# A change to a kernel

A Trainium2 kernel in raw Bass. Each change is traced through the code before it is run; then its result is given, and at the end why.

## The inputs

The reference program's inputs, by name, type and shape:

~~~text
L0_attn_hidden_states: float32 [4, 512, 512]
L0_attn_w_q_down: float32 [512, 192]
L0_attn_w_q_up_nope: float32 [192, 4096]
L0_attn_w_q_up_rope: float32 [192, 2048]
L0_attn_w_kv_down: float32 [512, 64]
L0_attn_w_k_rope: float32 [512, 64]
L0_attn_w_uk: float32 [4096, 64]
L0_attn_w_uv: float32 [4096, 64]
L0_attn_w_out: float32 [4096, 512]
L0_ffn_W_base: float32 [512, 512]
L0_ffn_b_base: float32 [512]
L0_ffn_lora_A: float32 [16, 8, 512]
L0_ffn_lora_B: float32 [16, 512, 8]
L0_ffn_router_W: float32 [16, 512]
L0_ffn_router_b: float32 [16]
L0_ffn_domain_prior: float32 [16]
L0_ffn_active: int32 [4]
~~~

## The kernel

This version passes the check below. Parts that the changes do not touch are left out, as marked.

~~~python
from contextlib import ExitStack
import numpy as np
import concourse.bass as bass
from concourse import mybir
F32 = mybir.dt.float32
F32R = mybir.dt.float32r
BF16 = mybir.dt.bfloat16
I32 = mybir.dt.int32
ALU = mybir.AluOpType
ACT = mybir.ActivationFunctionType
AX = mybir.AxisListType.X
P = 128
NB, S, D = 4, 512, 512
ST = S // P
# ... lines 15 to 29 left out
FIRST, DOWN = ST, 2 * ST
# ... lines 31 to 74 left out
def build(nc, hidden, w_q_down, w_q_up_nope, w_q_up_rope, w_kv_down, w_k_rope, w_uk, w_uv, w_out,
          W_base, b_base, lora_A, lora_B, router_W, router_b, domain_prior, active,
          rope_cos, rope_sin, rope_cosT, rope_sinT, out):
    with ExitStack() as ctx:
# ... lines 79 to 83 left out
        def place(name, shape, dt, at=None):
            size = int(np.prod(shape[1:])) * mybir.dt.size(dt)
            size = (size + 31) // 32 * 32
            where = cursor if at is None else at
            t = nc.alloc_sbuf_tensor_at(name, list(shape), dt, offset=where[0])
            where[0] += size
            assert where[0] <= sbuf_end, (name, where[0] - sbuf_end)
            return t
        wb_hi = place("wb_hi", [P, KC, WB], F32R)
        wb_lo = place("wb_lo", [P, KC, WB], F32R)
        lora_up = place("lora_up", [P, D], F32R)
        wd_hi = place("wd_hi", [P, KC, DC], F32R)
        wd_lo = place("wd_lo", [P, KC, DC], F32R)
        wq1_hi = place("wq1_hi", [P, H, HD], F32R)
        wq1_lo = place("wq1_lo", [P, H, HD], F32R)
        wq2 = place("wq2", [P, H, HD], F32R)
        x_sb = place("x_sb", [P, ST, D], F32)
        cq_hi = place("cq_hi", [P, 2, S], F32R)
        cq_lo = place("cq_lo", [P, 2, S], F32R)
        kT_hi = place("kT_hi", [P, S], F32R)
        kT_lo = place("kT_lo", [P, S], F32R)
        ckv = place("ckv", [P, ST, KVL], F32)
        cos_sb = place("cos_sb", [P, ST, HALF], F32)
        sin_sb = place("sin_sb", [P, ST, 2, HALF], F32)
        ident = place("ident", [P, P], F32)
        mask = place("mask", [P, S], F32)
        small = place("small", [P, 60], F32)
        def columns(at, n):
            return small[:, at:at + n]
        prior_row, three_halves, minus_one = columns(9, 4), columns(0, 1), columns(1, 1)
        logit, neg_logit_max, logit_exp, logit_sum = columns(13, 4), columns(17, 1), columns(18, 4), columns(22, 1)
        inv_logit_sum, alpha = columns(23, 1), columns(24, 4)
        neg_max = columns(28, 2 * RING).rearrange("p (r m) -> p r m", m=2)
        row_sum = columns(36, 2 * RING).rearrange("p (r m) -> p r m", m=2)
        inv_sum = columns(44, 2 * RING).rearrange("p (r m) -> p r m", m=2)
        ones, eps, minus_half = columns(52, 2), columns(54, 1), columns(55, 1)
        wait_slots = small[0:1, 56:60]
        region_a = [cursor[0]]
        wo_hi = place("wo_hi", [P, PAIRS, D], F32R)
        wo_lo = place("wo_lo", [P, PAIRS, D], F32R)
        region_b0 = cursor[0]
        nope_a = place("nope_a", [P, H, DN], F32, region_a)
        nope_b = place("nope_b", [64, H, DN], F32, region_a)
        rope_a = place("rope_a", [P, H, DR], F32, region_a)
        rope_bb = place("rope_bb", [P, H, DR], F32, region_a)
        uk_sb = place("uk_sb", [P, H, KVL], F32, region_a)
        nopeT_a = [place(f"nopeT_a{i}", [P, 4, P], F32, region_a) for i in range(2)]
        nopeT_b = [place(f"nopeT_b{i}", [P, 4, 64], F32, region_a) for i in range(2)]
        assert region_a[0] <= region_b0
        rb = [region_b0]
        xn = [place(f"xn{i}", [P, D], F32, rb) for i in range(2)]
        base_staging = [rb[0]]
        xT_hi = [place(f"xT_hi{i}", [P, KC, P], F32R, rb) for i in range(2)]
        xT_lo = [place(f"xT_lo{i}", [P, KC, P], F32R, rb) for i in range(2)]
        za = [place(f"za{i}", [P, 2, 64], F32, rb) for i in range(2)]
        zT_hi = [place(f"zT_hi{i}", [P, P], F32R, rb) for i in range(2)]
        zT_lo = [place(f"zT_lo{i}", [P, P], F32R, rb) for i in range(2)]
        down = [place(f"down{i}", [P, 3, P], F32, rb) for i in range(2)]
        k_sin = place("k_sin", [P, 2, HALF], F32, rb)
        wbase_nat = place("wbase_nat", [P, KC, D], F32, base_staging)
        lora_nat = place("lora_nat", [NZ + NE, D], F32, rb)
        up_nat = place("up_nat", [P, KC, P], F32, rb)
        up_b = place("up_b", [P, KC, NE, R], F32, rb)
        down_nat = place("down_nat", [P, KC, DC], F32, rb)
        active_sb = place("active_sb", [1, NE], I32, rb)
        gate_row = place("gate_row", [1, 2 * NE], F32, rb)
        prior_raw = place("prior_raw", [P, NE], F32, rb)
        bias_nat = place("bias_nat", [P, KC], F32, rb)
        after_staging = rb[0]
        rb = [region_b0]
# ... lines 154 to 194 left out
        ident_set, mask_set, up_zeroed, consts_set = sem("ident_set"), sem("mask_set"), sem("up_zeroed"), sem("consts_set")
# ... lines 196 to 206 left out
        stats_set = sem("stats_set")
# ... lines 208 to 213 left out
        x_moved = [sem(f"x_moved{i}") for i in range(2)]
        var_set, eps_added, rough_set = sem("var_set"), sem("eps_added"), sem("rough_set")
# ... lines 216 to 218 left out
        z_ps, logit_set, max_set, logit_exp_set = sem("z_ps"), sem("logit_set"), sem("max_set"), sem("logit_exp_set")
# ... lines 220 to 234 left out
        GROUPS_0, GROUPS = 3, 2 + ST
        ORDER = (FIRST, FIRST + 1, FIRST + 2, FIRST + 3, DOWN, 0, DOWN + 1, 1, DOWN + 2, DOWN + 3, 2, 3)
        ORDER_BANKS = (XZ[1], Y[1], Y[0], XZ[1], Y[1], Y[0], XZ[1], Y[1], XZ[1], Y[0], Y[1], Y[0])
        LAST_ORDER = tuple(range(ST))
        MIXED = len(ORDER)
        def alone(b):
            return b in (-1, NB - 1)
        def place_of(b, s):
            return s if alone(b) else ORDER.index(s)
# ... lines 244 to 249 left out
        def banks_of(b, s):
            if not alone(b):
                return ORDER_BANKS[ORDER.index(s)]
# ... lines 253 to 298 left out
        with nc.Block() as block:
            @block.sync
            def _(sp):
# ... lines 302 to 305 left out
                def move(b, t):
                    sp.wait_ge(x_out[t], 16 * (b + 1))
                    sp.dma_start(x_sb[:, t, :], x_next[t][:]).then_inc(x_moved[t // 2], 16)
# ... lines 309 to 376 left out
                for i in range(2):
                    sp.wait_ge(x_moved[i], 32 * (NB - 1) + 1)
# ... lines 379 to 381 left out
            def _(pool):
# ... lines 383 to 389 left out
                def rough_deviations(group, s, n):
                    pool.wait_ge(var_set, group + 1)
# ... lines 392 to 396 left out
                def down_deviations(b, s):
                    d, at = 4 * b + s - DOWN, slice(s, s + 1)
                    group = GROUPS_0 + GROUPS * b + (1, 3, 4, 5)[s - DOWN]
# ... lines 400 to 408 left out
                    nc.gpsimd.tensor_tensor(newton[:, at], newton[:, at], three_halves, ALU.add).then_inc(down_newton_set, 1)
# ... lines 410 to 413 left out
                def q_sum(m, head, par, cols=slice(0, S)):
                    pool.wait_ge(q_rot_set, m + 1)
                    q, turned = q_sums[par][64:P, head, cols], q_turned[par][64:P, head, cols]
                    nc.gpsimd.tensor_tensor(q, q, turned, ALU.add).then_inc(q_sum_set, 1)
                    pool.wait_ge(q_sum_set, m + 1)
                def qT_low(m, head, par, cols=slice(0, S)):
                    pool.wait_ge(qT_hi_set, m + 1)
                    nc.gpsimd.tensor_tensor(qT_lo[par][:, head, cols], q_sums[par][:, head, cols],
                                            f32(qT_hi[par][:, head, cols]), ALU.subtract).then_inc(qT_lo_set, 1)
                def first_queries(b):
                    pool.wait_ge(down_shift_set, 4 * (b + 1))
                    m = q_index(b + 1, 0, 0)
                    for head in range(2):
                        q_sum(m + head, head, 0)
                        qT_low(m + head, head, 0)
                        if head == 0:
                            pool.wait_ge(qT_lo_set, m + 1)
                def opening_queries():
                    for j, (head, cols) in enumerate(FIRST_PARTS):
                        if j:
                            before, where = FIRST_PARTS[j - 1]
                            qT_low(j - 1, before, 0, where)
                            pool.wait_ge(qT_lo_set, j)
                        q_sum(j, head, 0, cols)
                    qT_low(3, 1, 0, LATE)
                def opening():
                    pool.memset(ident[:], 0.0).then_inc(ident_set, 1)
                    pool.memset(mask[:], 0.0).then_inc(ident_set, 1)
                    pool.memset(up_nat[:], 0.0).then_inc(up_zeroed, 1)
                    pool.memset(ones, 1.0)
                    pool.memset(eps, EPS_LN)
                    pool.memset(minus_half, -0.5)
                    pool.memset(minus_one, -1.0).then_inc(x_moved[0], 1)
                    pool.memset(wait_slots, 0.0).then_inc(x_moved[1], 1)
                    pool.memset(three_halves, 1.5).then_inc(consts_set, 1)
                    pool.memset(cosT[0:64, :], 1.0).then_inc(turns_one, 1)
                    pool.wait_ge(ident_set, 2)
                    pool.affine_select(out=ident[:], in_=ident[:], compare_op=ALU.not_equal, fill=1.0, base=0,
                                       pattern=[[-1, P]], channel_multiplier=1).then_inc(ident_set, 1)
                    pool.affine_select(out=mask[:, S - P:S], in_=mask[:, S - P:S], compare_op=ALU.is_ge, fill=MASKED,
                                       base=0, pattern=[[-1, P]], channel_multiplier=1).then_inc(mask_set, 1)
                    pool.wait_ge(consts_set, 1)
                    pool.wait_ge(ident_set, 3)
                    z_constants()
                    rough_deviations(0, FIRST, 1)
                    rough_deviations(1, FIRST + 1, ST - 1)
                    pool.wait_ge(rope_hi_set, 1)
                    nc.gpsimd.tensor_tensor(wq2[64:P, :, KVL:HD], rope_bb[64:P, :, :], f32(wq2[64:P, :, KVL:HD]),
                                            ALU.subtract).then_inc(rope_lo_set, 1)
                    pool.wait_ge(rope_hi_set, 2)
                    pool.wait_ge(rope_lo_set, 1)
                    nc.gpsimd.tensor_tensor(wq1_lo[:, :, KVL:HD], rope_a[:], f32(wq1_hi[:, :, KVL:HD]),
                                            ALU.subtract).then_inc(rope_lo_set, 1)
                    pool.wait_ge(down_hi_set, 1)
                    nc.gpsimd.tensor_tensor(wd_lo[:], down_nat[:], f32(wd_hi[:]), ALU.subtract).then_inc(down_lo_set, 1)
                    rough_deviations(2, DOWN, ST)
                    opening_queries()
                def mixed_steps(b):
                    group = GROUPS_0 + GROUPS * b
                    rough_deviations(group, FIRST, ST)
                    pool.wait_ge(pv_done, PAIRS * (b + 1))
                    z_constants()
                    down_deviations(b, DOWN)
                    rough_deviations(group + 2, 0, ST)
                    for t in range(1, ST):
                        down_deviations(b, DOWN + t)
                    first_queries(b)
                def last_steps(b):
                    group = GROUPS_0 + GROUPS * b
# ... lines 483 to 515 left out
            def _(pe):
                def transpose_x(b, s):
                    pe.wait_ge(xn_set, tile_of(b, s) + 1)
                    for c in range(KC):
                        last = nc.tensor.transpose(X[0][:, c * P:(c + 1) * P],
                                                   xn[place_of(b, s) % 2][:, c * P:(c + 1) * P], ident[:])
                    last.then_inc(xT_ps, 1)
# ... lines 523 to 551 left out
                def transpose_z(b, s):
                    pe.wait_ge(za_set, ffn_tile_of(b, s) + 1)
                    nc.tensor.transpose(Z[0][:, 0:P], za[ffn_of(b, s) % 2][:].rearrange("p a z -> p (a z)"),
                                        ident[:]).then_inc(zT_ps, 1)
# ... lines 556 to 565 left out
                def transpose_down(b, s):
                    d = 4 * (b + 1) + s - DOWN
                    pe.wait_ge(down_set, d + 1)
                    pe.wait_ge(k_rot_set, d + 1)
                    for a in range(3):
                        last = nc.tensor.transpose(banks_of(b, s)[:, 1, a * P:(a + 1) * P], down[s % 2][:, a, :], ident[:])
                    last.then_inc(ckT_ps, 1)
# ... lines 573 to 626 left out
                        pe.wait_ge(outw_lo, i - 1)
                    elif i >= PAIRS // 2 + 3:
                        pe.wait_ge(outw_lo, i - 2)
                    bank = outw_bank(i)
                    for h in range(2):
                        last = nc.tensor.matmul(bank[64 * h:64 * h + 64, :], uv_nat[j][:, h, :],
                                                wout_nat[j][:, h, :], start=True, stop=True, tile_position=(0, 64 * h))
                    last.then_inc(outw_ps, 1)
                def opening_queries():
                    pe.wait_ge(ckT_hi, ST - 1)
                    pe.wait_ge(ckT_lo, ST - 1)
                    for j, (head, cols) in enumerate(FIRST_PARTS):
                        if j == 2:
                            transpose_down(-1, STEPS - 1)
                            pe.wait_ge(ckT_hi, ST)
                            pe.wait_ge(ckT_lo, ST)
                        if j >= 2:
                            pe.wait_ge(q_rot_set, j - 1)
                        q_products(j, 0, head, qT_ps[head], cols)
                def opening():
                    transpose_base()
                    transpose_x(-1, FIRST)
                    transpose_lora()
                    pe.wait_ge(turns_one, 1)
                    pe.wait_ge(gate_in, 16 * 2 * NE)
                    nc.tensor.matmul(gate_ps, cosT[0:1, 0:P], gate_row[:], start=True, stop=True).then_inc(gate_spread, 1)
                    pe.wait_ge(lora_lo_set, 1)
                    for s in range(FIRST, DOWN):
                        if s >= FIRST + 2:
                            pe.wait_ge(x_updated, s - FIRST - 1)
# ... lines 657 to 668 stand in the diff
                    pe.wait_ge(nope_in[0], 32)
                    pe.wait_ge(prior_set, 1)
                    transpose_nope(0, 0)
                    transpose_z(-1, DOWN - 1)
                    lora(-1, DOWN - 1)
                    pe.wait_ge(uk_in, 16)
                    pe.wait_ge(zT_hi_set, ST)
                    pe.wait_ge(zT_lo_set, ST)
                    pe.wait_ge(x_updated, ST - 1)
                    for g in range(G4):
                        if g + 1 == G4 // 2:
                            pe.wait_ge(nope_in[1], 32)
                        if g + 1 < G4:
                            transpose_nope(g + 1, (g + 1) % 2)
                        fold_query(g)
                        if g:
                            fold_output(g - 1)
                    fold_output(G4 - 1)
                    transpose_x(-1, DOWN)
                    for i in FOLDS_FIRST:
                        fold_output(i)
                    pe.wait_ge(down_hi_set, 1)
                    pe.wait_ge(down_lo_set, 1)
                    pe.wait_ge(fold_hi, G4)
                    pe.wait_ge(fold_lo, G4)
                    pe.wait_ge(x_updated, ST)
                    for s in range(DOWN, STEPS):
                        if s == DOWN + 1:
                            pe.wait_ge(outw_lo, PAIRS // 2)
                        elif s >= DOWN + 2:
                            pe.wait_ge(ckT_hi, s - DOWN - 1)
                            pe.wait_ge(ckT_lo, s - DOWN - 1)
                        pe.wait_ge(xT_hi_set, s - FIRST + 1)
                        pe.wait_ge(xT_lo_set, s - FIRST + 1)
                        down_products(-1, s, 0)
                        if s > DOWN:
                            transpose_down(-1, s - 1)
                        if s + 1 < STEPS:
                            transpose_x(-1, s + 1)
                        for i in FOLDS[s][0]:
                            fold_output(i)
                        down_products(-1, s, 1)
                        for i in FOLDS[s][1]:
                            fold_output(i)
                    pe.wait_ge(rope_lo_set, 2)
                    opening_queries()
                    pe.wait_ge(outw_hi, PAIRS)
                    pe.wait_ge(outw_lo, PAIRS)
                def steps(b, order):
                    for i, s in enumerate(order):
# ... lines 719 to 728 stand in the diff
                        if i and order[i - 1] < DOWN:
                            lora(b, order[i - 1])
                        if i == MIXED - 2:
                            pe.wait_ge(ckT_hi, 4 * (b + 2))
                            pe.wait_ge(ckT_lo, 4 * (b + 2))
                            q_products(q_index(b + 1, 0, 0), 0, 0, XZ[1][:, 0, :])
                    transpose_z(b, order[-1])
                    lora(b, order[-1])
                def mixed_steps(b):
                    steps(b, ORDER)
                def last_steps(b):
                    transpose_x(b, 0)
                    steps(b, LAST_ORDER)
                def q_products(m, n, head, bank, cols=slice(0, S)):
                    hi, lo, rest = (w[:, 2 * n + head, :]
                                    for w in (wq1_hi, wq1_lo, wq2))
                    parts = ((hi, cq_hi[:, 0, cols]), (lo, cq_hi[:, 0, cols]), (hi, cq_lo[:, 0, cols]),
                             (rest, cq_hi[:, 1, cols]), (rest, cq_lo[:, 1, cols]))
                    for j, (w, c) in enumerate(parts):
                        last = nc.tensor.matmul(bank[:, cols], w, c, start=(j == 0), stop=(j == 4))
                    last.then_inc(q_done, 1)
                def scores(b, g, u):
                    n = 80 * b + BODY * g + u
                    if u % UNITS < 2:
                        pe.wait_ge(qT_lo_set, q_index(b, BODY_PAIRS * g + u // UNITS, u % UNITS) + 1)
                    if known(g, u, 2):
                        pe.wait_ge(prob_set, n - 1)
                    par = (u // UNITS) % 2
                    members = [(c, (i + 1) * P, qT_hi[par][:, h, i * P:(i + 1) * P], qT_lo[par][:, h, i * P:(i + 1) * P])
                               for h, i, c in MEMBERS[u % UNITS]]
# ... lines 759 to 831 left out
                def attend(b):
                    def work(g, u):
# ... lines 834 to 848 left out
                        if output_rows(u) is not None and known(g, u, 3 * UNITS):
# ... lines 850 to 859 left out
            def _(act):
# ... lines 861 to 864 left out
                def z_high(b, s):
                    act.wait_ge(zT_ps, ffn_tile_of(b, s) + 1)
                    nc.scalar.activation(zT_hi[ffn_of(b, s) % 2][:], Z[0][:, 0:P], ACT.Copy).then_inc(zT_hi_set, 1)
                def gate_exponentials(b, s):
                    act.wait_ge(max_set, ffn_tile_of(b, s) + 1)
                    nc.scalar.activation(logit_exp, logit, ACT.Exp, bias=neg_logit_max, scale=1.0,
# ... lines 871 to 878 left out
                def ckT_high(b, s):
                    bank = banks_of(b, s)[:, 1, :]
                    rows = slice((s - DOWN) * P, (s - DOWN + 1) * P)
                    act.wait_ge(ckT_ps, 4 * (b + 1) + s - DOWN + 1)
                    nc.scalar.activation(cq_hi[:, :, rows], bank[:, 0:2 * P].rearrange("p (a q) -> p a q", a=2), ACT.Copy)
                    nc.scalar.activation(kT_hi[:, rows], bank[:, 2 * P:3 * P], ACT.Copy,
                                         scale=SCORE_SCALE).then_inc(ckT_hi, 1)
# ... lines 886 to 897 left out
                def query_hi(g):
                    act.wait_ge(fold_ps, g + 1)
                    nc.scalar.activation(wq1_hi[:, 4 * g:4 * g + 4, 0:KVL],
                                         fold_banks[g % 2][:, 0:256].rearrange("p (h r) -> p h r", h=4), ACT.Copy)
                    nc.scalar.activation(wq2[:, 4 * g:4 * g + 4, 0:KVL],
                                         fold_banks[g % 2][:, 256:512].rearrange("p (h r) -> p h r", h=4),
                                         ACT.Copy).then_inc(fold_hi, 1)
                def output_hi(i):
                    act.wait_ge(outw_ps, i + 1)
                    nc.scalar.activation(wo_hi[:, i, :], outw_bank(i), ACT.Copy).then_inc(outw_hi, 1)
                def opening_queries():
                    ckT_high(-1, STEPS - 1)
                    for j, (head, cols) in enumerate(FIRST_PARTS):
                        qT_high(j, head, 0, cols)
                def opening():
                    act.dma_start(wbase_nat[:], W_base.rearrange("(c p) h -> p c h", p=P)).then_inc(ffn_in, 16)
                    for t in range(ST):
                        act.dma_start(x_sb[:, t, :], hidden[0, t * P:(t + 1) * P, :]).then_inc(x_in[t], 16)
                    act.dma_start(uk_sb[:], w_uk.rearrange("(h d) r -> d h r", d=DN)).then_inc(uk_in, 16)
                    for c in range(KC):
                        base_high(c)
                    act.dma_start(nope_a[:, 0:16, :], w_q_up_nope[0:P, 0:16 * DN]
                                  .rearrange("q (h d) -> q h d", d=DN)).then_inc(nope_in[0], 16)
                    act.dma_start(nope_b[:, 0:16, :], w_q_up_nope[P:QL, 0:16 * DN]
                                  .rearrange("q (h d) -> q h d", d=DN)).then_inc(nope_in[0], 16)
                    xT_high(-1, FIRST)
                    act.wait_ge(loraT_ps, 1)
                    nc.scalar.activation(wb_hi[:, :, OH:W0], weights_ps[1][:, 0:KC * (NZ + NE)]
                                         .rearrange("p (c n) -> p c n", c=KC), ACT.Copy).then_inc(lora_hi_set, 1)
                    act.wait_ge(upT_ps, 1)
# ... lines 928 to 938 stand in the diff
                    nopeTa_copy(0, 0)
                    z_high(-1, DOWN - 1)
                    act.wait_ge(down_in, 48)
                    nc.scalar.activation(wd_hi[:], down_nat[:], ACT.Copy).then_inc(down_hi_set, 1)
                    for g in range(G4):
                        if g + 1 < G4:
                            nopeTa_copy(g + 1, (g + 1) % 2)
                        query_hi(g)
                        if g:
                            output_hi(g - 1)
                    output_hi(G4 - 1)
                    xT_high(-1, DOWN)
                    for i in FOLDS_FIRST:
                        output_hi(i)
                    for s in range(DOWN, STEPS):
                        if s > DOWN:
                            ckT_high(-1, s - 1)
                        if s + 1 < STEPS:
                            xT_high(-1, s + 1)
                        for i in FOLDS[s][0]:
                            output_hi(i)
                        down_copies(-1, s)
                        for i in FOLDS[s][1]:
                            output_hi(i)
                    opening_queries()
                def norm(b, s):
                    i = place_of(b, s)
                    if s >= DOWN:
                        act.wait_ge(down_shift_set, 4 * b + s - DOWN + 1)
                    elif i < FIRST:
                        act.wait_ge(shift_set, 2 * b + (2 if alone(b) and s else 1))
                    else:
                        act.wait_ge(shift_set, 2 * b + 2)
                    if i >= 2:
                        act.wait_ge(xT_ps, tile_of(b, s) - 1)
                    nc.scalar.activation(xn[i % 2][:], x_tile(b, s), ACT.Identity, bias=shift[:, s:s + 1],
                                         scale=rstd[:, s:s + 1]).then_inc(xn_set, 1)
                def steps(b, order):
                    norm(b, order[0])
                    xT_high(b, order[0])
# ... lines 979 to 987 stand in the diff
                            down_copies(b, s)
                def mixed_steps(b):
                    steps(b, ORDER)
                    qT_high(q_index(b + 1, 0, 0), 0, 0)
                    z_high(b, ORDER[-1])
                    qT_high(q_index(b + 1, 0, 1), 1, 0)
                def last_steps(b):
                    steps(b, LAST_ORDER)
                    z_high(b, LAST_ORDER[-1])
                def qT_high(m, head, par, cols=slice(0, S)):
                    act.wait_ge(q_sum_set, m + 1)
                    nc.scalar.activation(qT_hi[par][:, head, cols], q_sums[par][:, head, cols],
                                         ACT.Copy).then_inc(qT_hi_set, 1)
                def oT_high(b, g, p):
                    q = p - 2
                    act.wait_ge(pv_done, 16 * b + BODY_PAIRS * g + q + 1)
                    if q % 2 == 0 and known(g, UNITS * q, 4 * UNITS):
                        act.wait_ge(y_ps, 32 * b + ST * ((BODY_PAIRS // 2) * g + q // 2 - 1))
                    elif q % 2 == 1 and known(g, UNITS * q, 3 * UNITS):
                        act.wait_ge(y_ps, 32 * b + ST * ((BODY_PAIRS // 2) * g + q // 2))
                    nc.scalar.activation(oT_hi[oT_buffer(q)][:], o_ps, ACT.Copy).then_inc(oT_hi_set, 1)
                def attend(b):
                    def work(g, u):
                        k, p = u % UNITS, u // UNITS
                        n1 = BODY_PAIRS * g + p + 1
                        queries = within(g, u, UNITS * LAST_PAIR - 1)
                        if k == 0 and known(g, u, 2 * UNITS):
                            oT_high(b, g, p)
                        if k in (2, 4) and queries:
                            qT_high(q_index(b, n1, k // 2 - 1), k // 2 - 1, (p + 1) % 2)
# ... lines 1018 to 1021 left out
                        if within(g, u, SLOTS - 1):
# ... lines 1023 to 1026 left out
                            for m, (_, i, c) in enumerate(MEMBERS[k]):
                                w = (i + 1) * P
                                last = nc.scalar.activation(prob[u % RING][:, c:c + w], score_ps[u % 2][:, c:c + w],
                                                            ACT.Exp, bias=neg_max[:, u % RING, m:m + 1], scale=-1.0,
# ... lines 1031 to 1042 left out
            def _(dve):
                def row_stats(b, s):
                    if s < DOWN and not alone(b) and s >= FIRST:
                        dve.wait_ge(x_in[s - FIRST], 16 * (b + 2))
                    nc.vector.bn_stats(stats[:, s % ST, :], x_tile(b, s)).then_inc(stats_set, 1)
                def row_moments(s):
                    return nc.vector.bn_aggr(moments[:, s, :], stats[:, s % ST, :])
                def deviations(group, s, n, roughs):
                    at = slice(s, s + n)
                    dve.wait_ge(rough_set, roughs)
                    nc.vector.tensor_tensor(newton[:, at], rough[:, at], rough[:, at], ALU.mult).then_inc(newton_set, 1)
                    dve.wait_ge(newton_set, 3 * group + 1)
                    nc.vector.tensor_tensor(newton[:, at], newton[:, at], var_eps[:, at], ALU.mult).then_inc(newton_set, 1)
                    dve.wait_ge(newton_set, 3 * group + 2)
                    nc.vector.tensor_scalar(newton[:, at], newton[:, at], -0.5, 1.5, ALU.mult, ALU.add).then_inc(newton_set, 1)
                    dve.wait_ge(newton_set, 3 * group + 3)
                    nc.vector.tensor_tensor(rstd[:, at], newton[:, at], rough[:, at], ALU.mult).then_inc(rstd_set, 1)
                    dve.wait_ge(rstd_set, group + 1)
                    if not isinstance(group, int) or group >= 3:
                        nc.vector.scalar_tensor_tensor(out=shift[:, at], in0=moments[:, at, 0], scalar=-1.0, in1=rstd[:, at],
                                                       op0=ALU.mult, op1=ALU.mult).then_inc(shift_set, 1)
# ... lines 1064 to 1080 left out
                def gate_rows(b, s):
# ... lines 1082 to 1085 left out
                    nc.vector.tensor_scalar(alpha, logit_exp, inv_logit_sum, LORA_SCALE,
# ... lines 1087 to 1098 left out
                def z_low(b, s):
                    par = ffn_of(b, s) % 2
                    dve.wait_ge(zT_hi_set, ffn_tile_of(b, s) + 1)
                    nc.vector.tensor_tensor(zT_lo[par][0:64, :], Z[0][0:64, 0:P], f32(zT_hi[par][0:64, :]),
                                            ALU.subtract).then_inc(zT_lo_set, 1)
# ... lines 1104 to 1119 left out
                def ckT_low(b, s):
                    bank = banks_of(b, s)[:, 1, :]
                    rows = slice((s - DOWN) * P, (s - DOWN + 1) * P)
                    dve.wait_ge(ckT_hi, 4 * (b + 1) + s - DOWN + 1)
                    nc.vector.tensor_tensor(cq_lo[:, 0, rows], bank[:, 0:P], f32(cq_hi[:, 0, rows]), ALU.subtract)
                    nc.vector.tensor_tensor(cq_lo[0:64, 1, rows], bank[0:64, P:2 * P], f32(cq_hi[0:64, 1, rows]),
                                            ALU.subtract)
                    nc.vector.scalar_tensor_tensor(out=kT_lo[:, rows], in0=bank[:, 2 * P:3 * P], scalar=SCORE_SCALE,
                                                   in1=f32(kT_hi[:, rows]), op0=ALU.mult,
                                                   op1=ALU.subtract).then_inc(ckT_lo, 1)
# ... lines 1130 to 1154 left out
                def down_norms(part):
# ... lines 1156 to 1159 left out
                    elif part == 2:
                        dve.wait_ge(stats_set, 2 * ST)
                        for s in range(DOWN, STEPS):
                            last = row_moments(s)
                        last.then_inc(var_set, 1)
                    elif part == 3:
                        deviations(2, DOWN, ST, 3)
# ... lines 1167 to 1174 left out
                def opening_queries():
                    for j, (head, cols) in enumerate(FIRST_PARTS):
                        if j == 2:
                            ckT_low(-1, STEPS - 1)
                        q_rotary(j, head, 0, qT_ps[head], cols)
                def opening():
# ... lines 1181 to 1184 left out
                    nc.vector.bn_stats(stats[:, 0, :], x_sb[:, 0, :]).then_inc(stats_set, 1)
                    base_low(2)
                    base_low(3)
                    dve.wait_ge(stats_set, 1)
                    row_moments(FIRST).then_inc(var_set, 1)
                    for t in range(1, ST):
                        dve.wait_ge(x_in[t], 16)
                        nc.vector.bn_stats(stats[:, t, :], x_sb[:, t, :]).then_inc(stats_set, 1)
                    deviations(0, FIRST, 1, 1)
                    norm(FIRST)
                    dve.wait_ge(stats_set, ST)
                    for s in range(FIRST + 1, DOWN):
                        last = row_moments(s)
                    last.then_inc(var_set, 1)
                    fill_up()
                    xT_low(-1, FIRST)
                    dve.wait_ge(lora_hi_set, 1)
                    nc.vector.tensor_tensor(wb_lo[:, :, OH:W0], weights_ps[1][:, 0:KC * (NZ + NE)]
                                            .rearrange("p (c n) -> p c n", c=KC), f32(wb_hi[:, :, OH:W0]),
                                            ALU.subtract).then_inc(lora_lo_set, 1)
                    deviations(1, FIRST + 1, ST - 1, 2)
                    norm(FIRST + 1)
                    dve.wait_ge(up_hi, 1)
                    nc.vector.tensor_tensor(lora_up[64:P, :], weights_ps[0][64:P, :], f32(lora_up[64:P, :]),
                                            ALU.subtract).then_inc(up_lo, 1)
                    dve.wait_ge(gate_spread, 1)
                    nc.vector.tensor_scalar(prior_raw[:], gate_ps[:, NE:2 * NE], EPS_PRIOR, None, ALU.add).then_inc(prior_eps, 1)
                    dve.wait_ge(prior_ln, 1)
                    nc.vector.tensor_tensor(prior_row, gate_ps[:, 0:NE], prior_row, ALU.add).then_inc(prior_set, 1)
                    dve.wait_ge(prior_set, 1)
                    for s in range(FIRST, DOWN):
                        if s - 2 >= FIRST:
                            update_rows(-1, s - 2)
# ... lines 1218 to 1227 stand in the diff
                    z_low(-1, DOWN - 1)
                    update_rows(-1, DOWN - 1)
                    for g in range(G4):
                        if g + 1 < G4:
                            nopeTb_copy(g + 1, (g + 1) % 2)
                        query_lo(g)
                        if g:
                            output_lo(g - 1)
                        down_norms(g)
                    output_lo(G4 - 1)
                    dve.wait_ge(tables_in, 32)
                    xT_low(-1, DOWN)
                    for i in FOLDS_FIRST:
                        output_lo(i)
                    for s in range(DOWN, STEPS):
                        if DOWN < s < STEPS - 1:
                            norm(s + 1)
                        if s > DOWN:
                            ckT_low(-1, s - 1)
                        if s + 1 < STEPS:
                            xT_low(-1, s + 1)
                        for i in FOLDS[s][0]:
                            output_lo(i)
                        key_rotary(-1, s)
                        for i in FOLDS[s][1]:
                            output_lo(i)
                    dve.wait_ge(mask_set, 1)
                    dve.wait_ge(turns_one, 1)
                    dve.wait_ge(turns_in, 48)
                    opening_queries()
                def down_stats(b, s):
                    dve.wait_ge(x_updated, ffn_tile_of(b, s) + 1)
                    row_stats(b, s + FIRST)
                def own_stats(b, count):
                    if count == 0:
                        dve.wait_ge(y_added, 32 * (b + 1))
                    for t in (count, count + 1):
                        row_stats(b, t)
                def mixed_steps(b):
                    for i, s in enumerate(ORDER):
                        ready = ORDER[i - 2] if i >= 2 and ORDER[i - 2] < DOWN else None
                        if ready is not None:
# ... lines 1270 to 1285 stand in the diff
                            own_stats(b, 2 * i)
                        if i == 2:
# ... lines 1288 to 1295 stand in the diff
                            q_rotary(q_index(b + 1, 0, 0), 0, 0, XZ[1][:, 0, :])
                    q_scaled(q_index(b + 1, 0, 1), 1, 0, XZ[1][:, 1, :])
                    z_low(b, ORDER[-1])
                    q_turns(q_index(b + 1, 0, 1), 1, 0, XZ[1][:, 1, :])
                    update_rows(b, ORDER[-2])
                    update_rows(b, ORDER[-1])
                def last_steps(b):
                    dve.wait_ge(y_added, 32 * (b + 1))
                    row_stats(b, ST - 1)
                    xT_low(b, 0)
                    for t in range(1, ST):
                        dve.wait_ge(stats_set, 12 * b + 8 + t + 1)
                        last = row_moments(t)
                    last.then_inc(var_set, 1)
                    deviations(4 + 2 * b, 1, ST - 1, GROUPS_0 + GROUPS * b + 2)
                    for s in LAST_ORDER:
# ... lines 1312 to 1321 stand in the diff
                    update_rows(b, ST - 1)
                def q_scaled(m, head, par, bank, cols=slice(0, S)):
                    dve.wait_ge(q_done, m + 1)
                    nc.vector.tensor_tensor(q_sums[par][:, head, cols], bank[:, cols], cosT[:, cols], ALU.mult)
                def q_turns(m, head, par, bank, cols=slice(0, S)):
                    turned = q_turned[par][:, head, cols]
                    nc.vector.tensor_tensor(turned[64:96, :], bank[96:P, cols], sinT[96:P, cols], ALU.mult)
                    nc.vector.tensor_tensor(turned[96:P, :], bank[64:96, cols], sinT[64:96, cols],
                                            ALU.mult).then_inc(q_rot_set, 1)
                def q_rotary(m, head, par, bank, cols=slice(0, S)):
                    q_scaled(m, head, par, bank, cols)
                    q_turns(m, head, par, bank, cols)
                def inverse_sums(b, g, v):
                    n = 80 * b + BODY * g + v
                    dve.wait_ge(prob_set, n + 1)
                    k = len(MEMBERS[v % UNITS])
                    nc.vector.reciprocal(inv_sum[:, v % RING, 0:k], row_sum[:, v % RING, 0:k]).then_inc(inv_sum_set, 1)
                def add_output(b, two, t, bank=out_ps):
                    dve.wait_ge(y_ps, 32 * b + 4 * two + t + 1)
                    nc.vector.tensor_tensor(x_sb[:, t, :], bank, x_sb[:, t, :], ALU.add).then_inc(y_added, 1)
                def last_outputs(b, more):
                    for t in range(ST):
                        if more and t == 2:
                            xT_low(b, FIRST)
                        add_output(b, PAIRS // 2 - 1, t, last_out_ps[t])
                        if not more and t < ST - 1:
                            dve.wait_ge(y_added, 32 * b + 29 + t)
                            row_stats(b, t)
                        if not more and t == 0:
                            dve.wait_ge(stats_set, 12 * b + 8 + 1)
                            row_moments(0).then_inc(var_set, 1)
                        if not more and t == 1:
                            deviations(3 + 2 * b, 0, 1, GROUPS_0 + GROUPS * b + 1)
                def next_stats(b):
                    for s in range(FIRST, DOWN):
                        if s > FIRST:
                            dve.wait_ge(stats_set, 12 * b + 8 + s - FIRST)
                        row_stats(b, s)
                        if s > FIRST:
                            row_moments(s - 1)
                    dve.wait_ge(stats_set, 12 * b + 8 + ST)
                    row_moments(DOWN - 1).then_inc(var_set, 1)
                def attend(b, more):
                    def work(g, u):
# ... lines 1366 to 1368 left out
                        if more and g == BODIES - 1 and u == BODY + TAIL - 1:
                            deviations(3 + 2 * b, FIRST, ST, GROUPS_0 + GROUPS * b + 1)
# ... lines 1371 to 1386 left out
                        if k in (0, 2) and queries:
                            if not known(g, u, UNITS):
                                dve.wait_ge(x_moved[k // 2], 32 * b + 1)
# ... lines 1390 to 1393 left out
                        if output_rows(u) is not None and known(g, u, 3 * UNITS):
# ... lines 1395 to 1422 left out
~~~

## The check

Each version is built for the chip and then run in the instruction-level simulator with its race detector on. The run must end, and the outputs must be finite and agree with the reference within bounds. A version can fail by a data race, a semaphore race, a deadlock, NaN or inf, wrong values, a read of memory that it has not written, or a refusal by the build. The simulator fills memory that was never written with NaN and refuses most reads of bytes that still belong to an earlier tile.

## Change 1, to the kernel above

~~~diff
--- before.py
+++ after.py
@@ -657,12 +657,12 @@
                         pe.wait_ge(xT_hi_set, s - FIRST + 1)
                         pe.wait_ge(xT_lo_set, s - FIRST + 1)
                         ffn_products(-1, s, 0)
-                        if s + 1 < DOWN:
-                            transpose_x(-1, s + 1)
                         if s > FIRST:
                             if s == FIRST + 1:
                                 pe.wait_ge(up_lo, 1)
                             transpose_z(-1, s - 1)
+                        if s + 1 < DOWN:
+                            transpose_x(-1, s + 1)
                         ffn_products(-1, s, 1)
                         if s > FIRST:
                             lora(-1, s - 1)
@@ -719,10 +719,12 @@
                         products = ffn_products if s < DOWN else down_products
                         wait_for_products(b, s)
                         products(b, s, 0)
+                        if i and order[i - 1] < DOWN:
+                            transpose_z(b, order[i - 1])
                         if i + 1 < len(order):
                             transpose_x(b, order[i + 1])
-                        if i:
-                            (transpose_z if order[i - 1] < DOWN else transpose_down)(b, order[i - 1])
+                        if i and order[i - 1] >= DOWN:
+                            transpose_down(b, order[i - 1])
                         if i == MIXED - 1:
                             q_products(q_index(b + 1, 0, 1), 0, 1, XZ[1][:, 1, :])
                         products(b, s, 1)
@@ -928,11 +930,13 @@
                     nc.scalar.activation(lora_up[:], weights_ps[0], ACT.Copy).then_inc(up_hi, 1)
                     act.wait_ge(prior_eps, 1)
                     nc.scalar.activation(prior_row, prior_raw[:], ACT.Ln).then_inc(prior_ln, 1)
+                    act.wait_ge(consts_set, 1)
+                    nc.scalar.activation(logit_exp[0:1, 0:1], three_halves[0:1, :], ACT.Exp)
                     for s in range(FIRST, DOWN):
+                        if s > FIRST:
+                            z_high(-1, s - 1)
                         if s + 1 < DOWN:
                             xT_high(-1, s + 1)
-                        if s > FIRST:
-                            z_high(-1, s - 1)
                         gate_exponentials(-1, s)
                         if s >= DOWN - 2:
                             rotary_hi(s - DOWN + 2)
@@ -979,9 +983,12 @@
                     for i, s in enumerate(order):
                         if i + 1 < len(order):
                             norm(b, order[i + 1])
+                        if i and order[i - 1] < DOWN:
+                            z_high(b, order[i - 1])
+                        if i + 1 < len(order):
                             xT_high(b, order[i + 1])
-                        if i:
-                            (z_high if order[i - 1] < DOWN else ckT_high)(b, order[i - 1])
+                        if i and order[i - 1] >= DOWN:
+                            ckT_high(b, order[i - 1])
                         if s < DOWN:
                             gate_exponentials(b, s)
                         if s >= DOWN:
@@ -1218,10 +1225,10 @@
                         if FIRST < s < DOWN - 1:
                             norm(s + 1)
                         gate_logits(-1, s)
+                        if s > FIRST:
+                            z_low(-1, s - 1)
                         if s + 1 < DOWN:
                             xT_low(-1, s + 1)
-                        if s > FIRST:
-                            z_low(-1, s - 1)
                         gate_rows(-1, s)
                     update_rows(-1, DOWN - 2)
                     nopeTb_copy(0, 0)
@@ -1270,16 +1277,18 @@
                             update_rows(b, ready)
                             if ready >= FIRST:
                                 down_stats(b, ready)
+                                dve.wait_ge(stats_set, 12 * b + 8 + ready + FIRST + 1)
+                                row_moments(ready + FIRST).then_inc(var_set, 1)
                         if s < DOWN:
                             gate_logits(b, s)
+                        if i and ORDER[i - 1] < DOWN:
+                            z_low(b, ORDER[i - 1])
+                        if i == 3:
+                            deviations(4 + 2 * b, 0, ST, GROUPS_0 + GROUPS * b + 3)
                         if i + 1 < MIXED:
                             xT_low(b, ORDER[i + 1])
-                        if ready is not None and ready >= FIRST:
-                            dve.wait_ge(stats_set, 12 * b + 8 + ready + FIRST + 1)
-                        if i:
-                            (z_low if ORDER[i - 1] < DOWN else ckT_low)(b, ORDER[i - 1])
-                        if ready is not None and ready >= FIRST:
-                            row_moments(ready + FIRST).then_inc(var_set, 1)
+                        if i and ORDER[i - 1] >= DOWN:
+                            ckT_low(b, ORDER[i - 1])
                         if s < DOWN:
                             gate_rows(b, s)
                         if i < 2:
@@ -1288,8 +1297,6 @@
                             for t in range(ST):
                                 last = row_moments(t)
                             last.then_inc(var_set, 1)
-                        if i == 3:
-                            deviations(4 + 2 * b, 0, ST, GROUPS_0 + GROUPS * b + 3)
                         if s >= DOWN:
                             key_rotary(b, s)
                         if i == MIXED - 2:
@@ -1312,10 +1319,10 @@
                         if s >= 2:
                             update_rows(b, s - 2)
                         gate_logits(b, s)
+                        if s:
+                            z_low(b, s - 1)
                         if s + 1 < ST:
                             xT_low(b, s + 1)
-                        if s:
-                            z_low(b, s - 1)
                         gate_rows(b, s)
                     update_rows(b, ST - 2)
                     z_low(b, ST - 1)
~~~

### Trace

1. The hunks in order.
- PE `opening`: `transpose_z(-1, s - 1)` with its `up_lo` wait now precedes `transpose_x(-1, s + 1)`. Touches Z[0], X[0], za_set, zT_ps, xT_ps.
- PE `steps`: the z transpose goes before `transpose_x`, the down transpose stays after it.
- ACT `opening`: adds a `consts_set` wait and an Exp from `three_halves[0:1, :]` into `logit_exp[0:1, 0:1]`. `z_high` goes before `xT_high`.
- ACT `steps`: `z_high` before `xT_high`, `ckT_high` after.
- DVE `opening`: `z_low` before `xT_low`.
- DVE `mixed_steps`: the stats wait and `row_moments(ready + FIRST)` with its var_set increment move up next to `down_stats`. `z_low` moves before `xT_low`, and `deviations(4 + 2 * b, ...)` at i == 3 moves from after `gate_rows` to before `xT_low`.
- DVE: the old `deviations` place is removed.
- DVE `last_steps`: `z_low` before `xT_low`.

2. Opening, PE against ACT and DVE: can the new order form a cycle? At s = 4 there is no z work. At s = 5 PE runs `ffn_products(5, 0)`, waits `up_lo`, then `transpose_z(4)` waits za_set 1. That comes from the gate work of tile 4, which `gate_rows(-1, 4)` ends on DVE in its trip 4. It needs `gate_exponentials(4)` on ACT, behind only `xT_high(5)`, whose transpose PE issued in trip 4. `up_lo` is incremented before the DVE loop. At s = 5 ACT takes `z_high(4)`, then `xT_high(6)`; PE issues the transposes in the same order. DVE takes `gate_logits(5)`, `z_low(4)`, `xT_low(6)`, and `z_low` needs only zT_hi_set 1. If z_ps comes only with the second half of the products, that half sits behind `transpose_z(4)` and `transpose_x(6)`; the latter needs `norm(6)`, which DVE issues before `gate_logits(5)`. At s = 7 no `transpose_x` remains and z(6) runs alone. No cycle.

3. PSUM in that order. X[0] is written over KC*P = 512 fp32 columns, a whole 2 KiB bank, so Z[0] must lie in another bank. The PSUM page of the Trainium skill says engines collide per bank and quadrant; PE on X[0] beside ACT or DVE on Z[0] is therefore clean. Is X[0] overwritten too soon? PE waits `xT_hi_set, s - FIRST + 1` and the matching `xT_lo_set` before `ffn_products(s, 0)`, so both readers of tile s have finished before `transpose_x(s + 1)`. For Z[0], the previous tile's `z_low` must have ended. `lora(s - 2)` on PE stands before `transpose_z(s - 1)`; its own waits are left out, but its place relative to `transpose_z` is unaltered by the hunk.

4. SBUF double buffers. `z_high(s - 1)` writes `zT_hi[par]`, last read by `lora(s - 3)`. It waits for zT_ps of `transpose_z(s - 1)`, which PE issues after that lora; the tensor page states that matmuls complete in program order. `xT_high(s + 1)` overwrites the buffer of tile s - 1, whose products precede `transpose_x(s + 1)` on PE. `za` of tile s reuses the buffer of s - 2, whose transpose was seen through zT_hi_set in the earlier `z_low`. All three hold.

5. The new Exp. Operands: one partition, one column, fp32 in SBUF, no bias, the same form as the printed `ACT.Ln` call. Who writes `three_halves`? Pool's `pool.memset(three_halves, 1.5).then_inc(consts_set, 1)`, with no wait among the printed lines before it; ACT waits `consts_set, 1`, so the read is defined and cannot hang. exp(1.5) is about 4.48, finite.
Does the write to `logit_exp` race? The next writer is `gate_exponentials(-1, FIRST)`, also on ACT, which covers that column. DVE reads only after that instruction's completion semaphore. The PSUM page says the ScalarE queue is strict FIFO, and the dummy result is read by nobody. Two writes by one engine in queue order with no read between them remain; a detector stricter than queue order could object, but the column is rewritten before any use.

6. `steps` over ORDER = 4,5,6,7,8,0,9,1,10,11,2,3. At i = 1: `products(5, 0)`, z(4), x(6). At i = 4 (s = 8): z(7), then x(0). At i = 5 (s = 0): the previous tile is 8, so x(9), then down(8), as before. At i = 11: z(2), no x, then `q_products` into XZ[1]. ACT and DVE use the same conditions, so the queues agree. `norm(b, order[i + 1])` still precedes everything on ACT.

7. Moved moments. i = 2: ready = 4, `down_stats` does row 8. Count: opening 8, next_stats four, `own_stats` at i = 0 and 1 four, giving 12b + 16; row 8 gives 12b + 17. The wait is 12b + 8 + 4 + 4 + 1 = 12b + 17. It agrees. At i = 5, ready = 7: 12b + 20, also the fourth down row. The moments of row 8 are still taken before those of rows 0..3, so var_set's meaning by group (1, then 2, then 3, 4, 5) is kept.
Row 8 uses stats slot 8 % 4 = 0, which row 0 also used, and `row_moments(0)` follows. Is that new? In the old order `down_stats` likewise ran at the head of i = 2 and the moments of 0..3 at its end; the sequence of writes and reads on slot 0 is identical, so the values do not change through this edit.

8. `deviations` at i == 3 waits rough_set for group 3 + 6b + 2, that is 6b + 6. Pool does the down deviations of 8, then `rough_deviations(group + 2, 0, ST)`, which waits var_set group + 3. DVE gave those increments inside i = 2. Pool's other printed wait, `pv_done`, belongs to the finished attention. Can ACT or PE hold Pool? The printed lines show no such wait; the body of `down_deviations` is partly left out. Meanwhile ACT at i = 3 waits in `norm(8)` for down_shift_set from the same Pool chain, which needs no later DVE step. var_set of row 9 is now given before `deviations`, as it was before. Blocking `xT_low(8)` a little longer cannot close a loop, because nothing Pool needs lies behind it.
`norm(0)` at ACT i = 4 waits shift_set 2b + 2 from this call, now earlier. The columns 0..3 of rstd and shift were last read by norms of an earlier batch, whose transposes PE and DVE consumed long before.

9. Earlier var_set lets Pool write columns 8..11 of rstd and shift sooner. Their previous readers are the norms of the preceding batch or the opening, finished before this batch's attention. DVE's own writes use columns 0..3, so they are disjoint.

10. `last_steps`: trip 0 has no z; trip 1 does `z_low(0)`, `xT_low(2)`; trip 3 has `z_low(2)` only, and `z_low(3)` follows the loop. PE and ACT `steps` with LAST_ORDER match.

11. Weighing. No cycle, no changed bank overlap and no count that disagrees was found. The riskiest new access is the warm-up write to `logit_exp[0:1, 0:1]`; `act.wait_ge(consts_set, 1)` closes its read, and ACT's in-order queue before `gate_exponentials` closes its write. Left-out bodies (`lora`, `z_constants`, `down_deviations`) leave some doubt. The forecast is that the version passes.

Verdict before the run: it passes the check (chance of passing: 83 in 100).

### Result

The version failed with a data race.

~~~text
RaceCondition: Single-core race (core 0)
WRITE(small_67) without proper synchronization with prior op WRITE(small_67) which is Activation instruction #21, but this WRITE is only synchronized with Activation instructions through #20.
Prior Instruction I-10864 : ACT Activation wait:S[consts_set]>=1 out=[dt.float32@small_67_set+18:[[60, 1], [1, 1]]] in=[dt.float32@small_67_set:[[60, 1], [1, 1]], 0, 1, 0] func=ActivationFunctionType.Exp 
Current Instruction I-10868 : ACT Activation wait:S[max_set]>=1 out=[dt.float32@small_67_set+18:[[60, 128], [1, 4]], dt.float32@small_67_set+22:[[60, 128], [1, 1]]] in=[dt.float32@small_67_set+13:[[60, 128], [1, 4]], dt.float32@small_67_set+17:[[60, 128], [1, 1]], 1, 0] func=ActivationFunctionType.Exp  update:S[logit_exp_set]++1
~~~

## Trying a fix

Step 5 of the trace pairs these two writes but relies on queue order. I-10864, Activation #21, is the added Exp; it writes small_67+18, which is `logit_exp[0:1, 0:1]`, and increments nothing. I-10868 is `gate_exponentials(-1, FIRST)`; it writes columns 18 to 21 after waiting for max_set 1. That wait covers Activation work only through #20. The fault is the added Exp line without a completion increment. This repair supplies one and makes ACT wait for it before the loop. A semaphore of its own leaves every existing count alone, whereas another scratch column would rest on left-out uses of `small`. The change adds no other dummy write.

~~~diff
--- before.py
+++ after.py
@@ -206,4 +206,5 @@
         outw_ps, outw_hi, outw_lo = sem("outw_ps"), sem("outw_hi"), sem("outw_lo")
         stats_set = sem("stats_set")
+        exp_warmed = sem("exp_warmed")
         G4 = H // 4
         FOLDS_FIRST = (8,)
@@ -932,5 +933,6 @@
                     nc.scalar.activation(prior_row, prior_raw[:], ACT.Ln).then_inc(prior_ln, 1)
                     act.wait_ge(consts_set, 1)
-                    nc.scalar.activation(logit_exp[0:1, 0:1], three_halves[0:1, :], ACT.Exp)
+                    nc.scalar.activation(logit_exp[0:1, 0:1], three_halves[0:1, :], ACT.Exp).then_inc(exp_warmed, 1)
+                    act.wait_ge(exp_warmed, 1)
                     for s in range(FIRST, DOWN):
                         if s > FIRST:
~~~

The wait makes the warm-up write complete before any later ACT instruction, so `gate_exponentials` is ordered after #21. The Exp needs only consts_set, so the new wait cannot deadlock. One more semaphore is allocated, likely within the 256 on the core, of which some are reserved. No existing count changes. The remaining risk is a second race hidden behind this early stop, in the reordered z and x steps whose helper bodies are partly left out; the traced orders make that unlikely. Chance of passing: 86 in 100.

The patched version passed the check.

The run confirms that a completion increment and a wait on it order the two writes, and that no further fault shows in this check; the patched version was not run on a chip. The patch cures the fault and keeps the change whole. Its wait stands before the loop, so it also holds `xT_high(-1, FIRST + 1)` behind the Exp's completion. Just before the first `gate_exponentials` would do, a place that was not run. So a repair does not have to wait before the loop, as the try does, nor has the wait to stand on ACT: a DVE wait that the increment of max_set follows would also order the pair.

## Why change 1 failed

The deciding rule is the message's: queue order on ACT does not synchronise two writes to the same bytes. The Trainium skill's PSUM page calls the ScalarE queue strict FIFO, while its VectorE page reports stale same-engine reads after writes; the first concerns queue order and the second concerns reads, so the argument here rests on the message. Before the change no warm-up write to `logit_exp` existed. Chip harm is unclear: only a late landing would leave exp(1.5) in a logit exponential.

The trace in hindsight. Step 5 went wrong. It found the exact pair and wrote "a detector stricter than queue order could object, but the column is rewritten before any use". That assumes in-order issue makes the second write land last, and it closes a write-after-write pair by who reads the column. Step 11 repeats it: "ACT's in-order queue before `gate_exponentials` closes its write".

The printed code showed the gap. Among the printed lines no DVE wait ahead of the first `gate_logits` can depend on the added Exp: `prior_ln` comes from the Ln issued before it. The same file also orders same-engine pairs explicitly, as in `dve.wait_ge(rstd_set, group + 1)` before `shift` is computed.

The counts in steps 7 and 8 (12b + 17, 6b + 6) hold when recounted. The patched version keeps the moved z work of steps 2 to 4 and passes, so that work did not cause the reported race.

To carry over. When an added instruction writes scratch bytes that a later instruction on the same engine also writes, look for an explicit drain of that engine between them, or for a completion increment, on the first or on a compute instruction that follows it on that engine, that reaches the second's wait. FIFO issue order on ACT, or the value being dead, does not satisfy this check. The rule does not carry over to matmuls on PE of one row tile: `q_products` writes the same bytes with five of them, with no wait between, and passes.
